# A change to a kernel

A Trainium2 kernel in raw Bass. Each change is traced through the code before it is run; then its result is given, and at the end why.

## The inputs

From the reference program:

~~~python
kernel_name = 'mk_gps_d1_gnn_r8_0906a6'
~~~

The reference program's inputs, by name, type and shape:

~~~text
x: float32 [12500, 256]
src: int32 [212500]
dst: int32 [212500]
L0_gnn_W1: float32 [256, 128]
L0_gnn_b1: float32 [128]
L0_gnn_W2: float32 [128, 256]
L0_gnn_b2: float32 [256]
L0_mix_W_qk: float32 [2, 256, 256]
L0_mix_b_qk: float32 [2, 256]
L0_mix_W_v: float32 [256, 256]
L0_mix_b_v: float32 [256]
L0_mix_gamma: float32 [256]
L0_mix_beta: float32 [256]
L0_ffn_attention_mask: float32 [8, 1, 1, 512]
L0_ffn_wr: float32 [256, 1]
L0_ffn_br: float32 [1]
L0_ffn_w1: float32 [256, 1024]
L0_ffn_b1: float32 [1024]
L0_ffn_w2: float32 [1024, 256]
L0_ffn_b2: float32 [256]
~~~

## The kernel

This version passes the check below. Parts that the changes do not touch are left out, as marked.

~~~python
import concourse.bass as bass
from concourse import mybir
from contextlib import ExitStack
import math
def gps_layer_kernel(nc, x, src, dst, W1, b1, W2, b2, W_qk, b_qk, W_v, b_v, gamma, beta, attention_mask, wr, br,
                     w1, fb1, w2, fb2, out):
    f32, bf16, i32, i16 = mybir.dt.float32, mybir.dt.bfloat16, mybir.dt.int32, mybir.dt.int16
    ALU, ACT, AX = mybir.AluOpType, mybir.ActivationFunctionType, mybir.AxisListType
    ds = bass.ds
    P = 128
    N, D = x.shape
    F = W1.shape[1]
    HID = w1.shape[1]
    E = src.shape[0]
    TILES = math.ceil(N / P)
    TWOS = TILES // 2
    LAST = N - (TILES - 1) * P
    KD, KH = D // P, HID // P
    HALF = 8
    PAIR = 2 * HALF
    PAIRS = 4 * math.ceil(math.ceil(E / (PAIR * P)) / 4)
# ... lines 22 to 32 left out
    CHUNKS = PAIRS * PAIR
# ... lines 34 to 39 left out
    UNITS = PAIRS // UNIT // DEG_GROUPS
    ALL_UNITS = PAIRS // UNIT
    LANES = UNIT * PAIR // LANE
    TABLE1_PARTS = [(g * GROUP, (g + 1) * GROUP) for g in range(GROUPS - 1)]
    TABLE1_PARTS += [(TILES - GROUP, TILES - GROUP // 2), (TILES - GROUP // 2, TILES)]
    CTL_TILE = 4 * ROW // F
    KSEL = max(1, int(0.5 * N)) - 1
    EPS = 1e-5
    assert D == KD * P and F == P and HID == KH * P and GROUPS * GROUP == TILES and PAIRS <= P
    assert DEG_GROUPS * UNITS * UNIT == PAIRS and 1 < DEG_GROUPS < GROUPS - 2
    assert LEAD < XT_BUFS and 4 * ROW + 26 * PAIRS <= F * TILES and UNITS <= GROUP and ALL_UNITS % 2 == 0 and UNITS + GROUP <= ALL_UNITS and SUB >= WIN
    assert 0 < EDGES_IN_LAST <= ROW and PAD_NODE >= N and 2 * TWOS == TILES and 2 < TWOS
    assert HALF < LAST_CHUNKS and PAIRS % 2 == 0 and TILES // 2 + 1 < PAIRS // 2 - 1
    ctx = ExitStack()
    with ctx:
        def sb(name, shape, dt=f32):
            return ctx.enter_context(nc.sbuf_tensor(name, shape, dt))
        def sem(name):
            return ctx.enter_context(nc.semaphore(name))
        table = [nc.dram_tensor(f"table{i}", [TILES * P, F], f32).ap() for i in range(2)]
        base_rows = nc.dram_tensor("base_rows", [TILES * P, D], f32).ap()
        xs = sb("xs", [P, TILES, D])
        acc = sb("acc", [P, TILES + 1, F])
        indices = sb("indices", [P, CHUNKS + 2 * SETS * PAIR])
        src_idx = indices[:, 0:CHUNKS // 2].bitcast(i16)
        dst_of = indices[:, CHUNKS // 2:CHUNKS].bitcast(i16)
        idx_now = indices[:, CHUNKS:CHUNKS + 2 * SETS * PAIR].bitcast(i32).rearrange("p (a c) -> p a c", a=2)
        folded = sb("folded", [P, KD * F + (KD + 3) * D + 2 * P])
# ... lines 68 to 73 left out
        gW1 = folded[:, 0:KD * F].rearrange("p (k f) -> p k f", k=KD)
        Pmix, rest = folded[:, KD * F:KD * (F + D)].rearrange("p (k d) -> p k d", k=KD), KD * (F + D)
        gW2, crow, wrrow = (folded[:, rest + i * D:rest + (i + 1) * D] for i in range(3))
        from_base, below_base = (folded[:, rest + 3 * D + i * P:rest + 3 * D + (i + 1) * P] for i in range(2))
        b1row = sb("b1row", [P, F])
# ... lines 79 to 83 left out
        base_col = sb("base_col", [P, 2 * PAIRS])
        sm = sb("sm", [P, 64])
        ARENA = 12160
        arena = sb("arena", [P, ARENA])
        at = [0]
        def carve(*dims, dt=f32, start=None):
            if start is not None:
                at[0] = start
            n = math.prod(dims)
            words = n if dt not in (bf16, i16) else n // 2
            v = arena[:, at[0]:at[0] + words]
            at[0] += words
            assert at[0] <= ARENA, at[0]
            if dt != f32:
                v = v.bitcast(dt)
            names = " ".join("abcd"[:len(dims)])
            sizes = {"abcd"[i]: dims[i] for i in range(len(dims))}
            return v if len(dims) == 1 else v.rearrange(f"p ({names}) -> p {names}", **sizes)
        oh_r = carve(OH_BUFS, LANES, SUB * LANE, dt=bf16, start=0)
        oh_q = carve(OH_BUFS, LANES, WIN * LANE, dt=bf16)
        wide_r = carve(2, HALF, SUB, dt=bf16, start=0)
        wide_q = carve(2, HALF, SUBS * TILES, dt=bf16)
# ... lines 106 to 114 left out
        ones_row = carve(P)[0:1, :]
        mean_of = carve(P)
        statsA = carve(GROUP, 6)
        mean2, ssq, dif = carve(GROUP), carve(GROUP), carve(GROUP)
        iota_n = carve(P)
# ... lines 120 to 131 stand in the diff
        En = carve(2, KD, P)
        behind_En = at[0]
        GT = carve(KD, D, start=of_keys)
        lam = carve(KD, D)
# ... lines 136 to 143 stand in the diff
        x1 = carve(D)
        ln = carve(D)
        base = carve(D)
        aggs = carve(F)
        H = carve(KH, P)
# ... lines 149 to 162 left out
        before = carve(TILES)
        selw = carve(TILES)
        zer = carve(TILES)
        selection_end = at[0]
        assert selection_end <= PAIR * F and PAIRS % 2 == 0
# ... lines 168 to 174 left out
        acc_slots = TILES * F // (HG * D)
        arena_slots = (ARENA - selection_end) // (HG * D)
        SLOTS = acc_slots + 2 + arena_slots
        assert SLOTS == STEPS and indices.shape[1] == HG * D and folded.shape[1] == HG * D
# ... lines 179 to 182 left out
        in_arena = arena[:, ARENA - arena_slots * HG * D:ARENA].rearrange("p (s j d) -> p s j d", s=arena_slots, j=HG)
# ... lines 184 to 187 left out
        rrow = accf[0:1, 4 * ROW:4 * ROW + 26 * PAIRS].rearrange("p (r n) -> p r n", r=13)
        low_row = rrow[:, 5, PAIRS:PAIRS + ALL_UNITS]
        low_of = carve(ALL_UNITS, start=ARENA - PAIRS)
        steps32 = carve(SUBS * TILES, start=ARENA - PAIRS - SUBS * TILES)
        stats = sb("stats", [P, 6])
# ... lines 193 to 199 stand in the diff
        pDeg = bank[7]
        both = wts
        ramp2 = bank[7][:, 0:2 * P]
        def h1_slot(n):
            return bank[XT_BUFS + n % H1_SLOTS][:, 0:F]
        s_tail_zero = sem("x_tail_zeroed")
# ... lines 206 to 243 left out
        s_gath = [[sem(f"gathered{h}_{k}") for k in range(HALF // 2)] for h in range(4)]
        s_S = [[sem(f"S_ready{i}_{h}") for h in range(2)] for i in range(2)]
        s_sum = [[sem(f"visit_summed{i}_{h}") for h in range(2)] for i in range(2)]
        s_fl = [[sem(f"visit_added{i}_{h}") for h in range(2)] for i in range(2)]
        s_xb = [sem(f"extra_base_ready{i}") for i in range(2)]
        s_xS = [sem(f"extra_S_ready{i}") for i in range(2)]
        s_xsum = [sem(f"extra_visit_summed{i}") for i in range(2)]
        s_xfl = [sem(f"extra_visit_added{i}") for i in range(2)]
# ... lines 252 to 260 left out
        s_mE = sem("mix_exps_ready")
        s_mET = sem("mix_exps_transposed")
        s_mEe = sem("mix_exps_evacuated")
        s_mG = sem("mix_sums_ready")
# ... lines 265 to 270 stand in the diff
        s_aggs = sem("agg_scaled")
        s_dxn = sem("ff_xn_ready")
        s_dT = sem("ff_first_transposed")
        s_dTe = sem("ff_first_evacuated")
# ... lines 275 to 302 left out
        def bc(ap, shape):
            return ap.broadcast_to(shape)
        own_table = "the kernel's own control table holds no other"
        def within(eng, value, least, most):
            return eng.snap(nc.s_assert_within(value, least, most, skip_runtime_bounds_check_because=own_table))
        def control_words(engine_type, g, first, n):
            _, words = nc.values_load_multi_w_load_instructions(
                ctl[0:1, ds(g, 1), first:first + n].rearrange("p a c -> p (a c)"), engines=[engine_type], min_val=0,
                max_val=(1 << 31) - 1, skip_runtime_bounds_check_because=own_table)
            return words
        def places(eng, word):
            return [(within(eng, (word >> (16 * h + 7)) & (P - 1), 0, TILES - 1),
                     within(eng, (word >> (16 * h)) & (P - 1), 0, P - 1)) for h in range(2)]
        def next_turns(eng, word):
            return [within(eng, (word >> (16 + 8 * h)) & (P - 1), 0, P - 1) for h in range(2)]
        def stage(eng, word, k):
            rel = eng.snap(word >> (8 * k))
            return within(eng, rel & 0x7F, 0, TILES - 1), eng.snap((rel >> 7) & 1)
        def extra_steps(eng, engine_type, g, word):
            begin = nc.values_load(ctl[0:1, ds(g, 1), 3:4].rearrange("p a c -> p (a c)"), engines=[engine_type],
                                   min_val=0, max_val=2 * (TILES + 1) * PAIRS)
            begin = eng.snap(begin)
            windows = [within(eng, (word >> (8 * h)) & 0xFF, 1, TILES) for h in range(2)]
            return [(begin, windows[0]), (eng.snap(begin + windows[0] + 1), windows[1])]
        @block.sync
        def _(sp):
# ... lines 329 to 346 left out
            sp.dma_start(xs[0:LAST, TILES - 1, :], x[(TILES - 1) * P:N, :]).then_inc(s_xtail, 16)
# ... lines 348 to 359 left out
            for first, past in TABLE1_PARTS:
                sp.wait_ge(s_hAe, past)
                sp.dma_start(table_t[0][:, first:past, :], acc[:, first:past, :]).then_inc(s_tab1, 16)
            with sp.Fori(0, TILES) as t:
                sp.wait_ge(s_fin, t + 1)
                sp.dma_start(table_t[1][:, ds(t, 1), :], acc[:, ds(t, 1), :]).then_inc(s_tab2, 16)
# ... lines 366 to 369 left out
            with sp.Fori(0, TILES) as t:
                sp.wait_ge(s_base, t + 1)
                sp.dma_start(base_t[:, ds(t, 1), :], base.rearrange("p (a d) -> p a d", a=1)).then_inc(s_basew, 16)
# ... lines 373 to 400 left out
        def _(pool):
# ... lines 402 to 415 left out
            pool.affine_select(out=below_base[:, :], in_=below_base[:, :], compare_op=ALU.is_ge, fill=0.0, base=P - 2,
                               pattern=[[-1, P]], channel_multiplier=-1).then_inc(s_masks, 1)
            pool.iota(steps32, [[1, SUBS * TILES]], base=0, channel_multiplier=0,
                      allow_small_or_imprecise_dtypes=True).then_inc(s_const, 1)
            pool.iota(lanes32, [[1, SUB], [0, LANE]], base=0, channel_multiplier=0,
# ... lines 421 to 423 left out
            pool.tensor_scalar(q_by_lane, lanes32[:, 0:WIN * LANE], float(SUB), None, ALU.mult).then_inc(s_const, 1)
# ... lines 425 to 428 left out
            def next_indices(gg):
                pool.tensor_copy(idx_now[:, gg % 2, :], src_idx[:, gg * SETS * PAIR:(gg + 1) * SETS * PAIR])\
                    .then_inc(s_idx, 1)
            def gather_layer(layer):
                for gg in range(sets):
                    pool.wait_ge(s_idx, layer * sets + gg + 1)
                    for i in range(SETS):
                        for h in range(2):
                            pool.wait_ge(s_sum[layer][h], gg * SETS + i + 1)
                            quarter = 2 * (i % 2) + h
                            real = HALF if gg * SETS + i < PAIRS - 1 else min(HALF, LAST_CHUNKS - h * HALF)
                            for k in range(real):
                                c = i * PAIR + h * HALF + k
                                pool.indirect_dma_start(
                                    ring[:, quarter * HALF + k, :], None, table[layer],
                                    bass.IndirectOffsetOnAxis(ap=idx_now[:, gg % 2, c:c + 1], axis=0),
                                ).then_inc(s_gath[quarter][k // 2], 16)
                        if i == 1 and gg + 1 < sets:
                            next_indices(gg + 1)
            pool.wait_ge(s_eTe, 2 * (PAIR // 4))
# ... lines 449 to 455 left out
        def _(act):
            act.dma_start(gW1[:, :, :], W1.rearrange("(k p) f -> p k f", p=P)).then_inc(s_w1, 16)
            for e in range(2):
                for b in range(PAIR // 4):
                    i = e * (PAIR // 4) + b
                    act.wait_ge(s_eT, i + 1)
                    view = bank[i % 2][:, 0:4 * PAIRS].rearrange("p (c g) -> p g c", g=PAIRS)
                    to = (dst_of if e == 0 else src_idx)[:, 0:CHUNKS].rearrange("p (g c) -> p g c", c=PAIR)
                    act.activation(to[:, :, 4 * b:4 * b + 4], view, ACT.Copy).then_inc(s_eTe, 1)
            def evacuate_x(n):
# ... lines 466 to 468 left out
                act.activation(xTA[:, n % XT_BUFS, :], bank[n % XT_BUFS][:, 0:D], ACT.Copy).then_inc(s_TAe, 1)
# ... lines 470 to 489 left out
                if n >= behind:
                    evacuate_h1(n - behind)
                    if (n - behind) % GROUP == GROUP // 3 and (n - behind) // GROUP + 1 < GROUPS:
                        deviations((n - behind) // GROUP + 1)
# ... lines 494 to 500 stand in the diff
                act.wait_ge(s_mG, t + 1)
                for j in range(2):
                    tile = 2 * t + j if isinstance(t, int) else act.snap(t * 2 + j)
                    last = act.activation(xn[:, j, :], xs[:, ds(tile, 1), :].rearrange("p a d -> p (a d)"), ACT.Identity,
                                          bias=nmr[:, ds(tile, 1)], scale=rstd[:, ds(tile, 1)])
                last.then_inc(s_mxn, 1)
                act.wait_ge(s_mT, t + 1)
                act.activation(xT.rearrange("p k n -> p (k n)"), pT[:, :], ACT.Copy).then_inc(s_mTe, 1)
                act.wait_ge(s_mb, t + 1)
                act.activation(sm[:, 22:24], sm[:, 20:22], ACT.Exp)
                for k in range(KD):
                    last = act.activation(ET[:, k, 0:n], pK[:, 2 * k * P:2 * k * P + n], ACT.Exp, bias=sm[:, 24 + k:25 + k],
                                          accum_out=sm[:, 26 + k:27 + k])
                last.then_inc(s_mE, 1)
                act.wait_ge(s_mET, t + 1)
                act.activation(En.rearrange("p j k n -> p (j k n)"), pE[:, :], ACT.Copy).then_inc(s_mEe, 1)
# ... lines 517 to 522 stand in the diff
            act.wait_ge(s_m3, 2)
            act.activation(sm[:, 34:36], sm[:, 32:34], ACT.Sqrt, bias=epscol[:, 0:1]).then_inc(s_m2, 1)
            act.wait_ge(s_m1, 4)
            act.activation(Pmix[:, :, :].rearrange("p k d -> p (k d)"), pG[:, :], ACT.Copy).then_inc(s_m2, 1)
            act.wait_ge(s_mixed, 1)
            def ff_xn(t):
                act.activation(xnD, xs[:, ds(t, 1), :].rearrange("p a d -> p (a d)"), ACT.Identity,
                               bias=nmr[:, ds(t, 1)], scale=rstd[:, ds(t, 1)]).then_inc(s_dxn, 1)
            def ff_of_tile(t, following):
                act.wait_ge(s_dT, t + 1)
                act.activation(T3.rearrange("p k n -> p (k n)"), pT[:, 0:3 * P], ACT.Copy).then_inc(s_dTe, 1)
# ... lines 534 to 538 left out
                act.activation(T3[:, 0:KD, :].rearrange("p k n -> p (k n)"), pT[:, 0:D], ACT.Copy).then_inc(s_lTe, 1)
# ... lines 540 to 546 left out
            with act.Fori(0, TILES - 1) as t:
                ff_of_tile(t, act.snap(t + 1))
# ... lines 549 to 558 left out
        def _(pe):
            pe.wait_ge(s_const, 5)
            pe.wait_ge(s_w1, 16)
            for k in range(KD):
                last = nc.tensor.matmul(bank[4][:, 0:F], mean_of, gW1[:, k, :], start=(k == 0), stop=(k == KD - 1))
            last.then_inc(s_mean, 1)
            def transpose_edges(e):
                pe.wait_ge((s_rowsf, s_srcf)[e], 1)
                rows = (dst_rows, src_rows)[e]
                for b in range(PAIR // 4):
                    i = e * (PAIR // 4) + b
                    if i >= 2:
                        pe.wait_ge(s_eTe, i - 1)
                    for c in range(4):
                        k = 4 * b + c
                        last = nc.tensor.transpose(bank[i % 2][:, c * PAIRS:(c + 1) * PAIRS],
# ... lines 575 to 578 left out
            for i in range(4):
                last = nc.tensor.transpose(bank[6][0:1, i * P:i * P + PAIRS], rng[0:PAIRS, i:i + 1],
# ... lines 581 to 583 left out
            nc.tensor.matmul(bank[6][:, 0:ALL_UNITS], ones_row, low_row, start=True, stop=True)\
              .then_inc(s_low, 1)
            nc.tensor.matmul(bank[6][:, P:P + 2 * PAIRS], ones_row, rrow[:, 12, :], start=True, stop=True)\
              .then_inc(s_low, 1)
            transpose_edges(1)
            pe.wait_ge(s_eTe, 2 * (PAIR // 4))
            pe.wait_ge(s_w1c, 1)
            def transposes_a(n):
# ... lines 592 to 597 left out
                for k in range(KD):
                    last = nc.tensor.transpose(bank[n % XT_BUFS][:, k * P:(k + 1) * P], xs[:, n, k * P:(k + 1) * P],
# ... lines 600 to 609 left out
            def first_columns(g):
                first = g * UNITS // 2
                n = ((g + 1) * UNITS - 1) // 2 - first + 1
                _, words = nc.values_load_multi_w_load_instructions(
                    cols_row[0:1, first:first + n], engines=[mybir.EngineType.PE], min_val=0, max_val=(1 << 31) - 1)
                cols = []
                for w in words:
                    w = pe.snap(w)
                    for col in (w & 0xFFF, w >> 12):
                        cols.append(pe.snap(nc.s_assert_within(
                            pe.snap(col), 0, SUBS * TILES - 1,
                            skip_runtime_bounds_check_because="the kernel's own table of columns holds no other")))
                return cols[g * UNITS % 2:]
            def degrees_of_unit(u, col):
                pe.wait_ge(s_oh, u + 1)
                window = pDeg[0:SUB, ds(col, WIN)]
                for c in range(UNIT * PAIR):
# ... lines 627 to 630 left out
            def degrees_in_full(gg, first, last_gg):
                for par in range(2):
                    pe.wait_ge(s_oh, gg * 2 + par + 1)
                    for c in range(HALF):
                        last = nc.tensor.matmul(pDeg[0:SUB, 0:SUBS * TILES], wide_r[:, par, c, :], wide_q[:, par, c, :],
                                                start=(first and par == 0 and c == 0),
                                                stop=(last_gg and par == 1 and c == HALF - 1))
# ... lines 638 to 648 left out
            with pe.Else():
                degrees_in_full(0, True, False)
                with pe.Fori(1, PAIRS - 1) as gg:
# ... lines 652 to 657 left out
                    transposes_a(n)
                if n >= LEAD:
                    h1_a(n - LEAD)
            def held(value):
                return value if isinstance(value, int) else pe.snap(value)
# ... lines 663 to 669 stand in the diff
                        before[k]()
                    if k >= chunks:
                        continue
# ... lines 673 to 691 stand in the diff
                pe.wait_ge(s_mxn, t + 1)
                for j in range(2):
                    for k in range(KD):
                        last = nc.tensor.transpose(pT[:, (2 * k + j) * P:(2 * k + j + 1) * P],
                                                   xn[:, j, k * P:(k + 1) * P], ident[:, :])
                last.then_inc(s_mT, 1)
            def mix_keys(t, e):
                if e == 0:
                    pe.wait_ge(s_mTe, t + 1)
                for k in range(KD):
                    last = nc.tensor.matmul(pK[:, 2 * e * P:2 * (e + 1) * P], Wk[:, k, e * P:(e + 1) * P], xT[:, k, :],
# ... lines 703 to 705 left out
            def mix_2(t):
                pe.wait_ge(s_mE, t + 1)
                for j in range(2):
                    for k in range(KD):
                        last = nc.tensor.transpose(pE[:, (j * KD + k) * P:(j * KD + k + 1) * P],
                                                   ET[:, k, j * P:(j + 1) * P], ident[:, :])
                last.then_inc(s_mET, 1)
            def mix_3(t):
                pe.wait_ge(s_mEe, t + 1)
                for k in range(KD):
                    for j in range(2):
                        last = nc.tensor.matmul(pG[:, k * D:(k + 1) * D], En[:, j, k, :], xn[:, j, :],
                                                start=(j == 0), stop=(j == 1))
# ... lines 719 to 725 stand in the diff
                gg1 = held(gg * 32 + 32)
                g1 = held(g + 1)
                _, extra = control_words(mybir.EngineType.PE, g, 1, 2)
                extra_visits(0, gg1, g, par, extra, last_pair)
                if mixing and par == 0:
                    visit(0, gg1, g1, 2 * par, {6: lambda: mix_1(gg)})
                    visit(0, gg1, g1, 2 * par + 1, {4: lambda: mix_keys(gg, 0), 6: lambda: mix_keys(gg, 1)})
                elif mixing:
                    visit(0, gg1, g1, 2 * par, {6: lambda: mix_2(gg)})
                    visit(0, gg1, g1, 2 * par + 1, {4: lambda: mix_3(gg)})
                else:
                    visit(0, gg1, g1, 2 * par, {}, last_pair)
                    visit(0, gg1, g1, 2 * par + 1, {}, last_pair)
            with pe.Fori(0, TILES // 2) as gg:
                for par in range(2):
                    pair_of_layer_1(gg, par, True)
            pe.wait_ge(s_m3, 1)
            for c in range(KD):
                for k in range(KD):
# ... lines 745 to 750 stand in the diff
                                               ident[:, :])
            last.then_inc(s_m1, 1)
            pe.wait_ge(s_m2, 1)
            for c in range(KD):
                for k in range(KD):
                    last = nc.tensor.matmul(pE[:, c * D:(c + 1) * D], GT[:, k, c * P:(c + 1) * P], Wv[:, k, :],
                                            start=(k == 0), stop=(k == KD - 1))
            last.then_inc(s_m1, 1)
            for par in range(2):
                pair_of_layer_1(TILES // 2, par, False)
            pe.wait_ge(s_m3, 3)
            for k in range(KD):
                for c in range(KD):
                    last = nc.tensor.matmul(pG[:, k * D:(k + 1) * D], WqT[:, c, k * P:(k + 1) * P], lam[:, c, :],
                                            start=(c == 0), stop=(c == KD - 1))
            last.then_inc(s_m1, 1)
            for c in range(KD):
                last = nc.tensor.matmul(pT[:, 0:D], bqb[:, c, :], lam[:, c, :], start=(c == 0), stop=(c == KD - 1))
            last.then_inc(s_m1, 1)
            with pe.Fori(TILES // 2 + 1, PAIRS // 2 - 1) as gg:
                for par in range(2):
                    pair_of_layer_1(gg, par, False)
            for par in range(2):
                pair_of_layer_1(PAIRS // 2 - 1, par, False, last_pair=(par == 1))
            pe.wait_ge(s_mixed, 1)
            pe.wait_ge(s_fw, 32)
            def ff_1(t):
                pe.wait_ge(s_dxn, t + 1)
                pe.wait_ge(s_aggs, t + 1)
                nc.tensor.transpose(pT[:, 0:P], aggs, ident[:, :])
                for k in range(KD):
                    last = nc.tensor.transpose(pT[:, (k + 1) * P:(k + 2) * P], xnD[:, k * P:(k + 1) * P], ident[:, :])
# ... lines 783 to 790 left out
            def ff_2(t):
                pe.wait_ge(s_ln, t + 1)
                for k in range(KD):
                    last = nc.tensor.transpose(pT[:, k * P:(k + 1) * P], ln[:, k * P:(k + 1) * P], ident[:, :])
                last.then_inc(s_lT, 1)
            def ff_hidden_of(t, first, past):
                if first == 0:
                    pe.wait_ge(s_lTe, t + 1)
                for h in range(first, past):
# ... lines 800 to 807 left out
            def ff_3_of(t, first, past):
                pe.wait_ge(s_H, t * 2 + (first // (KH // 2) + 1))
                for h in range(first, past):
# ... lines 811 to 818 left out
            def pair_of_layer_2(gg, par, last_pair=False):
                g = gg * 2 + par
                gg1 = held(gg * 32 + (32 + 32 * (PAIRS // 2)))
                g1 = held(g + 1)
                flags, extra = control_words(mybir.EngineType.PE, g, 1, 2)
                (t0, f0), (t1, f1) = (stage(pe, flags, k) for k in range(2))
                extra_visits(1, gg1, g, par, extra, last_pair)
                visit(1, gg1, g1, 2 * par,
                      {1: lambda: of_tile(f1, ff_3, t1, 0), 4: lambda: of_tile(f1, ff_3, t1, 1),
                       6: lambda: of_tile(f0, ff_1, t0)}, last_pair)
# ... lines 829 to 837 left out
            flags, = control_words(mybir.EngineType.PE, PAIRS, 1, 1)
# ... lines 839 to 855 left out
            for i in range(1 + len(ROUNDS)):
                pe.wait_ge(s_part, i + 1)
                nc.tensor.matmul(bank[2][:, 0:CAND], ones_m, part, start=True, stop=True).then_inc(s_cnt, 1)
# ... lines 859 to 865 left out
            nc.tensor.matmul(bank[4][:, 0:1], ones_m, sm[:, 51:52], start=True, stop=True).then_inc(s_cnt, 1)
        @block.vector
        def _(dve):
# ... lines 869 to 883 left out
            dve.wait_ge(s_eTe, PAIR // 4)
# ... lines 885 to 902 left out
            def scales_of_group(g):
# ... lines 904 to 907 left out
                dve.tensor_tensor(both[:, gs], rstd[:, gs], dinv[:, gs], ALU.mult).then_inc(s_both, 1)
# ... lines 909 to 966 left out
            def in_full(gg, first):
                for par in range(2):
                    if not first:
                        dve.wait_ge(s_ohu, gg * 2 + par - 1)
                    one_hots(((wide_r[:, par], r16, SUB), (wide_q[:, par], q32, SUBS * TILES)),
                             ds(gg * PAIR + par * HALF, HALF), HALF)
            def control_table():
# ... lines 974 to 997 left out
                link(dve.scalar_tensor_tensor(tmp_r, flag_r, 128.0, rel_r, ALU.mult, ALU.add))
                link(dve.scalar_tensor_tensor(done_w, tmp_r[:, 0:PAIRS + 1], 256.0, tmp_r[:, 1:PAIRS + 2], ALU.mult,
# ... lines 1000 to 1012 left out
                link(dve.scalar_tensor_tensor(both_r, cnt2[:, :, 1], 256.0, cnt2[:, :, 0], ALU.mult, ALU.add))
                link(dve.tensor_tensor(both_r, both_r, some_r, ALU.mult))
                link(dve.tensor_copy(words(2, PAIRS), both_r))
                link(dve.tensor_tensor(steps_r, cnt2[:, :, 0], cnt2[:, :, 1], ALU.add))
                link(dve.scalar_tensor_tensor(steps_r, steps_r, 2.0, some_r, ALU.add, ALU.mult))
# ... lines 1018 to 1027 left out
            with dve.Else():
                steps[0] = links_before
                dve.tensor_scalar(q32, q32, 1.0 / SUB, None, ALU.mult).then_inc(s_bn, 1)
                dve.wait_ge(s_bn, 1)
                in_full(0, True)
                with dve.Fori(1, PAIRS) as gg:
# ... lines 1034 to 1051 left out
            dve.memset(sm[:, 16:18], -3.0e38)
            dve.memset(sm[:, 18:20], 0.0)
            link(dve.memset(Gs, 0.0))
            dve.wait_ge(s_small, 16 * 11)
            dve.wait_ge(s_tab1, 16 * len(TABLE1_PARTS))
# ... lines 1057 to 1078 stand in the diff
                        base = sm[:, 61:62]
                        dve.tensor_copy(base, base_col[:, ds(g * 2 + h, 1)]).then_inc(s_xb[layer], 1)
# ... lines 1081 to 1102 stand in the diff
                dve.scalar_tensor_tensor(a, a, di, b1row[:, :], ALU.mult, ALU.add).then_inc(s_fin0, 1)
                dve.wait_ge(s_fin0, t + 1)
                dve.tensor_scalar(a, a, 0.0, di, ALU.max, ALU.mult).then_inc(s_fin, 1)
            def mix_1(t, n):
                k = [0]
# ... lines 1108 to 1112 left out
                step(dve.tensor_reduce(sm[:, 28:30], pK[:, :].rearrange("p (k n) -> p k n", k=KD)[:, :, 0:n], AX.X,
# ... lines 1114 to 1120 left out
            def mix_3(t):
                dve.wait_ge(s_mE, t + 1)
                dve.tensor_tensor(sm[:, 18:20], sm[:, 18:20], sm[:, 22:24], ALU.mult).then_inc(s_mch2, 1)
                dve.wait_ge(s_mch2, t + 1)
                dve.tensor_tensor(sm[:, 18:20], sm[:, 18:20], sm[:, 26:28], ALU.add)
                dve.wait_ge(s_mG, t + 2)
                for k in range(KD):
# ... lines 1128 to 1171 stand in the diff
                link(dve.bn_stats(stats2[:, c, :], lam[:, c, :]))
                link(dve.bn_aggr(mv[:, :], stats2[:, c, :]))
# ... lines 1174 to 1181 stand in the diff
            link(dve.tensor_tensor(sm[:, 36:38], sm[:, 36:38], sm[:, 34:36], ALU.mult))
            link(dve.tensor_tensor(sm[:, 36:38], sm[:, 10:12], sm[:, 36:38], ALU.subtract))
            for c in range(KD):
# ... lines 1185 to 1202 stand in the diff
            class Chain:
                PER = 7
                def __init__(self, k=0):
                    self.k = k
                def step(self, t, ins):
                    self.k += 1
                    assert self.k <= Chain.PER
                    ins.then_inc(s_dch, 1)
                    dve.wait_ge(s_dch, t * Chain.PER + self.k)
            def ff_1(t, ch):
                ch.step(t, dve.tensor_scalar(aggs, acc[:, ds(t, 1), :].rearrange("p a f -> p (a f)"), dinv[:, ds(t, 1)],
                                             None, ALU.mult))
                dve.sem_inc(s_aggs, 1)
                ch.step(t, dve.tensor_tensor(x1, xs[:, ds(t, 1), :].rearrange("p a f -> p (a f)"), crow[:, :],
                                             ALU.add))
                dve.sem_inc(s_passed, 1)
            def ff_norm(t, ch):
# ... lines 1220 to 1226 left out
                dve.tensor_scalar(ln, x1, mv[:, 0:1], sm[:, 41:42], ALU.subtract, ALU.mult).then_inc(s_ln, 1)
            def ff_route(t, ch):
                dve.wait_ge(s_ln, t + 1)
                dve.wait_ge(s_basew, t * 16 + 16)
                dve.tensor_tensor(base, x1, ln, ALU.add).then_inc(s_base, 1)
                dve.wait_ge(s_base, t + 1)
                ch.step(t, dve.tensor_tensor_reduce(out=x1, in0=ln, in1=wrrow[:, :], scale=1.0, scalar=0.0,
                                                    op0=ALU.mult, op1=ALU.add, accum_out=sm[:, 42:43]))
                ch.step(t, dve.tensor_tensor(sm[:, 43:44], sm[:, 42:43], brcol[:, :], ALU.add))
                dve.tensor_copy(wts[:, ds(t, 1)], sm[:, 43:44])
                assert ch.k == Chain.PER
            def ff_3(t):
                rows = xs[:, ds(t, 1), :].rearrange("p a f -> p (a f)")
# ... lines 1240 to 1242 left out
                dve.tensor_scalar(rows, rows, sm[:, 43:44], None, ALU.mult).then_inc(s_wd, 1)
            def ff_route_and_3(t):
                ff_route(t, Chain(Chain.PER - 2))
                ff_3(t)
            def pair_of_layer_2(g, last=False):
                g1, g3 = (g + 1, g + 3) if isinstance(g, int) else (dve.snap(g + 1), dve.snap(g + 3))
                now, flags, extra = control_words(mybir.EngineType.DVE, g, 0, 3)
# ... lines 1250 to 1272 stand in the diff
                for i, (b, n) in enumerate(ROUNDS):
                    for c in range((1 << n) - 1):
                        dve.memset(steps_of[:, i, c:c + 1].bitcast(i32), (c + 1) << b)
                link(dve.memset(zer, 0.0))
                link(dve.tensor_tensor_scan(lower, ident[:, :], bc(zer[:, 0:1], [P, P]), 0.0, ALU.add, ALU.add))
                link(dve.tensor_tensor(lower, lower, ident[:, :], ALU.subtract))
                link(dve.tensor_scalar(sm[:, 57:58], lower[:, LAST:LAST + 1], 1.0, 3.0e38, ALU.subtract, ALU.mult))
            pair_of_layer_2(0)
            with dve.Fori(1, PAIRS - 1) as g:
# ... lines 1282 to 1284 left out
            flags, = control_words(mybir.EngineType.DVE, PAIRS, 1, 1)
            (tend, _), (t1, f1) = (stage(dve, flags, k) for k in range(2))
            dve.wait_ge(s_fl[1][1], PAIRS)
            with dve.If(f1 > 0):
                ff_route_and_3(t1)
            def leftover(t, before):
                ch = Chain()
                ff_1(t, ch)
                if before is not None:
                    ff_3(before)
# ... lines 1295 to 1297 left out
            with dve.If(tend + 1 < TILES):
                with dve.Fori(tend + 1, TILES) as t:
# ... lines 1300 to 1303 left out
            link(dve.tensor_tensor(wts[:, TILES - 1:TILES], wts[:, TILES - 1:TILES], lower[:, LAST:LAST + 1], ALU.mult))
# ... lines 1305 to 1308 left out
            link(dve.tensor_scalar(sm[:, 55:56], bank[2][:, 0:1], float(KSEL), None, ALU.is_ge))
            link(dve.tensor_scalar(sm[:, 58:59], sm[:, 55:56], 2.0, -1.0, ALU.mult, ALU.add))
            link(dve.tensor_scalar(sm[:, 56:57], sm[:, 55:56], float(KSEL - (N - KSEL + 1)), float(N - KSEL + 1),
                                   ALU.mult, ALU.add))
            link(dve.tensor_scalar(ws, wts[:, :], sm[:, 58:59], None, ALU.mult))
            link(dve.tensor_tensor(ws[:, TILES - 1:TILES], ws[:, TILES - 1:TILES], lower[:, LAST:LAST + 1], ALU.mult))
            link(dve.tensor_tensor(ws[:, TILES - 1:TILES], ws[:, TILES - 1:TILES], sm[:, 57:58], ALU.add))
            for i, (b, n) in enumerate(ROUNDS):
                m = (1 << n) - 1
                link(dve.tensor_tensor(cand_i[:, 0:m], steps_of[:, i, 0:m].bitcast(i32), bc(key_i, [P, m]),
# ... lines 1319 to 1326 left out
                link(dve.tensor_scalar(cand[:, 0:m], bank[2][:, 0:m], sm[:, 56:57], 0.0, ALU.is_ge, ALU.add,
                                       accum_out=rb))
                link(dve.tensor_scalar(add_i, rb, float(1 << b), None, ALU.mult))
                link(dve.tensor_tensor(key_i, key_i, add_i, ALU.bitwise_or))
            link(dve.tensor_scalar(key, key, sm[:, 58:59], None, ALU.mult))
# ... lines 1332 to 1337 left out
            link(dve.tensor_copy(colsum, bank[2][:, 0:TILES]))
            link(dve.tensor_tensor_scan(before, colsum, zer, 0.0, ALU.add, ALU.add))
            link(dve.tensor_tensor(before, before, colsum, ALU.subtract))
            link(dve.tensor_tensor(before, before, bank[3][:, 0:TILES], ALU.add))
            link(dve.tensor_scalar(sm[:, 59:60], bank[4][:, 0:1], -1.0, float(KSEL), ALU.mult, ALU.add))
            link(dve.scalar_tensor_tensor(selw, before, sm[:, 59:60], eq, ALU.is_lt, ALU.mult))
# ... lines 1344 to 1357 left out
            for i in range(STEPS):
                dve.wait_ge(s_tl[i], 16)
                first = selected_rows(i)
                if i == STEPS - 1:
                    first.then_inc(s_tf, 1)
# ... lines 1363 to 1385 left out
~~~

## The check

Each version is built for the chip and then run in the instruction-level simulator with its race detector on. The run must end, and the outputs must be finite and agree with the reference within bounds. A version can fail by a data race, a semaphore race, a deadlock, NaN or inf, wrong values, a read of memory that it has not written, or a refusal by the build. The simulator fills memory that was never written with NaN and refuses most reads of bytes that still belong to an earlier tile.

## Change 1, to the kernel above

~~~diff
--- before.py
+++ after.py
@@ -120,12 +120,13 @@
         lanes32 = carve(SUB * LANE)
         assert at[0] <= ARENA - PAIRS - SUBS * TILES
         ring = carve(2 * PAIR, F, start=0)
-        S = carve(2, HALF, P)
+        S_even = carve(2, HALF, P)
         after_S = at[0]
-        Wk = carve(KD, D)
+        S_odd = carve(2, HALF, P, start=ARENA - 2 * HALF * P)
+        Wk = carve(KD, D, start=after_S)
         Wv = carve(KD, D)
-        Wq = carve(KD, D)
         xn = carve(2, D)
+        Wq = xn
         of_keys = at[0]
         xT = carve(KD, 2 * P)
         ET = carve(KD, 2 * P)
@@ -136,8 +137,11 @@
         WqT = carve(KD, D)
         assert at[0] == behind_En
         Gs = carve(KD, D)
+        bqb = Gs[:, 0, :].rearrange("p (k n) -> p k n", k=KD)
         bvrow = carve(D)
-        bqb = carve(KD, P)
+        assert at[0] <= ARENA - 2 * HALF * P
+        def S_of(layer, par, h):
+            return (S_odd if layer == 0 and par == 1 else S_even)[:, h]
         fw1 = carve(KD, HID, start=after_S)
         fw2 = carve(KH, D)
         xnD = gW1[:, :, :].rearrange("p k f -> p (k f)")
@@ -193,7 +197,9 @@
         stats2 = sb("stats2", [P, 2, 6])
         mv = sb("mv", [P, 2])
         bank = [ctx.enter_context(nc.psum_tensor(f"bank{i}", [P, 512], f32)) for i in range(8)]
-        visit_sum = [bank[0], bank[1]]
+        def visit_sum(layer, par, h):
+            first = par * F if layer == 0 else 0
+            return bank[h][:, first:first + F]
         pT, pK, pE, pG = bank[2], bank[3], bank[4], bank[5]
         pY1, pY = bank[3], bank[4]
         pH = [bank[5], bank[6]]
@@ -265,6 +271,7 @@
         s_mu = sem("mix_sums_added")
         s_mch2 = sem("mix_sum_chain")
         s_mz = sem("mix_weights_loaded")
+        s_wq = sem("query_weights_loaded")
         s_m1, s_m2, s_m3 = sem("lambda_pe"), sem("lambda_evacuated"), sem("lambda_dve")
         s_mixed = sem("mixer_folded")
         s_fw = sem("ff_weights_loaded")
@@ -494,7 +501,6 @@
             act.wait_ge(s_small, 16 * 11)
             act.wait_ge(s_tab1, 16 * len(TABLE1_PARTS))
             act.dma_start(Wk, W_qk[1].rearrange("(k p) e -> p k e", p=P)).then_inc(s_mz, 16)
-            act.dma_start(Wq, W_qk[0].rearrange("(k p) e -> p k e", p=P)).then_inc(s_mz, 16)
             act.dma_start(Wv, W_v.rearrange("(k p) e -> p k e", p=P)).then_inc(s_mz, 16)
             act.dma_start(bvrow, row(b_v)).then_inc(s_mz, 16)
             def mix(t, n):
@@ -517,6 +523,8 @@
             with act.Fori(0, TWOS - 1) as t:
                 mix(t, 2 * P)
             mix(TWOS - 1, P + LAST)
+            act.wait_ge(s_mG, TWOS + 1)
+            act.dma_start(Wq, W_qk[0].rearrange("(k p) e -> p k e", p=P)).then_inc(s_wq, 16)
             for i, (dsts, srcs) in enumerate(((GT, pT), (WqT, pK))):
                 act.wait_ge(s_m1, i + 1)
                 act.activation(dsts.rearrange("p k d -> p (k d)"), srcs[:, :], ACT.Copy).then_inc(s_m2, 1)
@@ -663,7 +671,8 @@
             def missing(quarter, k):
                 of_last = quarter * HALF - PAIR + k
                 return sum(c >= LAST_CHUNKS for c in (of_last, of_last + 1))
-            def sum_half(layer, h, quarter, gg1, before, last_pair):
+            def sum_half(layer, quarter, gg1, before, last_pair):
+                par, h = quarter // 2, quarter % 2
                 chunks = min(HALF, LAST_CHUNKS - h * HALF) if last_pair else HALF
                 for k in range(HALF):
                     if k in before:
@@ -673,19 +682,19 @@
                     if k % 2 == 0:
                         less = 16 * missing(quarter, k) * (layer + last_pair)
                         pe.wait_ge(s_gath[quarter][k // 2], held(gg1 - less) if less else gg1)
-                    last = nc.tensor.matmul(visit_sum[h][:, 0:F], S[:, h, k, :], ring[:, quarter * HALF + k, :],
+                    last = nc.tensor.matmul(visit_sum(layer, par, h), S_of(layer, par, h)[:, k, :], ring[:, quarter * HALF + k, :],
                                             start=(k == 0), stop=(k == chunks - 1))
                 return last
             def visit(layer, gg1, g1, quarter, before, last_pair=False):
                 h = quarter % 2
                 pe.wait_ge(s_S[layer][h], g1)
-                sum_half(layer, h, quarter, gg1, before, last_pair).then_inc(s_sum[layer][h], 1)
+                sum_half(layer, quarter, gg1, before, last_pair).then_inc(s_sum[layer][h], 1)
             def extra_visits(layer, gg1, g, par, word, last_pair=False):
                 with pe.If(word > 0):
                     for h, (begin, windows) in enumerate(extra_steps(pe, mybir.EngineType.PE, g, word)):
                         with pe.Fori(0, windows) as i:
                             pe.wait_ge(s_xS[layer], begin + i + 1)
-                            sum_half(layer, h, 2 * par + h, gg1, {}, last_pair).then_inc(s_xsum[layer], 1)
+                            sum_half(layer, 2 * par + h, gg1, {}, last_pair).then_inc(s_xsum[layer], 1)
                         pe.wait_ge(s_xS[layer], begin + windows + 1)
                         pe.sem_inc(s_xsum[layer], 1)
             def mix_1(t):
@@ -719,7 +728,7 @@
                 last.then_inc(s_mG, 1)
             pe.wait_ge(s_ctl, 1)
             pe.wait_ge(s_small, 16 * 11)
-            pe.wait_ge(s_mz, 16 * 4)
+            pe.wait_ge(s_mz, 16 * 3)
             pe.sem_inc(s_mG, 1)
             def pair_of_layer_1(gg, par, mixing, last_pair=False):
                 g = gg * 2 + par
@@ -745,6 +754,7 @@
                     last = nc.tensor.transpose(pT[:, k * D + c * P:k * D + (c + 1) * P], Gs[:, c, k * P:(k + 1) * P],
                                                ident[:, :])
             last.then_inc(s_m1, 1)
+            pe.wait_ge(s_wq, 16)
             for c in range(KD):
                 for k in range(KD):
                     last = nc.tensor.transpose(pK[:, c * D + k * P:c * D + (k + 1) * P], Wq[:, k, c * P:(c + 1) * P],
@@ -1057,22 +1067,22 @@
             for layer in range(2):
                 for h in range(2):
                     dve.sem_inc(s_sum[layer][h], 2)
-            def build(g, h, turn, base):
+            def build(layer, par, g, h, turn, base):
                 return dve.scalar_tensor_tensor(
-                    S[:, h], bc(dst_of[:, ds(g * PAIR + h * HALF, HALF)].rearrange("p (c a) -> p c a", a=1), [P, HALF, P]),
+                    S_of(layer, par, h), bc(dst_of[:, ds(g * PAIR + h * HALF, HALF)].rearrange("p (c a) -> p c a", a=1), [P, HALF, P]),
                     base, bc(ramp2[:, ds(turn, P)].rearrange("p (a n) -> p a n", a=1), [P, HALF, P]),
                     ALU.subtract, ALU.is_equal)
-            def build_main(layer, g, h, turn):
-                build(g, h, turn, base_col[:, ds(g * 2 + h, 1)]).then_inc(s_S[layer][h], 1)
-            def add(h, t, turn):
+            def build_main(layer, par, g, h, turn):
+                build(layer, par, g, h, turn, base_col[:, ds(g * 2 + h, 1)]).then_inc(s_S[layer][h], 1)
+            def add(layer, par, h, t, turn):
                 for k, mask in enumerate((from_base, below_base)):
                     a = acc[:, ds(t + k, 1), :].rearrange("p a f -> p (a f)")
-                    last = dve.scalar_tensor_tensor(a, visit_sum[h][:, 0:F], mask[:, ds(turn, 1)], a, ALU.mult, ALU.add)
+                    last = dve.scalar_tensor_tensor(a, visit_sum(layer, par, h), mask[:, ds(turn, 1)], a, ALU.mult, ALU.add)
                 return last
-            def add_main(layer, h, place, g3):
+            def add_main(layer, par, h, place, g3):
                 dve.wait_ge(s_sum[layer][h], g3)
-                add(h, *place).then_inc(s_fl[layer][h], 1)
-            def extra_visits(layer, g, at_places, word):
+                add(layer, par, h, *place).then_inc(s_fl[layer][h], 1)
+            def extra_visits(layer, par, g, at_places, word):
                 with dve.If(word > 0):
                     for h, (begin, windows) in enumerate(extra_steps(dve, mybir.EngineType.DVE, g, word)):
                         tile, turn = at_places[h]
@@ -1081,22 +1091,22 @@
                         dve.wait_ge(s_xb[layer], begin + 1)
                         dve.sem_inc(s_passed, 1)
                         with dve.Fori(0, windows) as i:
-                            build(g, h, turn, base).then_inc(s_xS[layer], 1)
+                            build(layer, par, g, h, turn, base).then_inc(s_xS[layer], 1)
                             dve.wait_ge(s_xsum[layer], begin + i + 1)
                             here = nc.s_assert_within(
                                 tile + i, 0, TILES - 1,
                                 skip_runtime_bounds_check_because="a window begins at or below a node of the graph")
-                            add(h, here, turn).then_inc(s_xfl[layer], 1)
+                            add(layer, par, h, here, turn).then_inc(s_xfl[layer], 1)
                             dve.wait_ge(s_xfl[layer], begin + i + 1)
                             dve.tensor_scalar(base, base, float(P), None, ALU.add).then_inc(s_xb[layer], 1)
                             dve.wait_ge(s_xb[layer], begin + i + 2)
                             dve.sem_inc(s_passed, 1)
-                        dve.memset(S[:, h], 0.0).then_inc(s_xS[layer], 1)
+                        dve.memset(S_of(layer, par, h), 0.0).then_inc(s_xS[layer], 1)
                         dve.sem_inc(s_xfl[layer], 1)
-            def first_builds(layer):
-                now, = control_words(mybir.EngineType.DVE, 0, 0, 1)
+            def builds_of_pair(layer, g):
+                now, = control_words(mybir.EngineType.DVE, g, 0, 1)
                 for h, (_, turn) in enumerate(places(dve, now)):
-                    build_main(layer, 0, h, turn)
+                    build_main(layer, g % 2, g, h, turn)
             def finish_layer_1(t):
                 a = acc[:, ds(t, 1), :].rearrange("p a f -> p (a f)")
                 di = dinv[:, ds(t, 1)]
@@ -1128,44 +1138,48 @@
                     last = dve.scalar_tensor_tensor(Gs[:, k, :], Gs[:, k, :], sm[:, 22 + k:23 + k],
                                                     pG[:, k * D:(k + 1) * D], ALU.mult, ALU.add)
                 last.then_inc(s_mu, 1)
-            def pair_of_layer_1(g, two, n, before, last=False):
-                g1, g3 = (g + 1, g + 3) if isinstance(g, int) else (dve.snap(g + 1), dve.snap(g + 3))
+            def pair_of_layer_1(g, par, two, n, before, last=False):
+                g1, g2, g3 = (g + 1, g + 2, g + 3) if isinstance(g, int) else [dve.snap(g + i) for i in (1, 2, 3)]
                 now, flags, extra = control_words(mybir.EngineType.DVE, g, 0, 3)
-                at_places, turns = places(dve, now), next_turns(dve, flags)
+                at_places = places(dve, now)
+                if not last:
+                    later, = control_words(mybir.EngineType.DVE, g2, 0, 1)
+                    turns = [turn for _, turn in places(dve, later)]
                 t0, f0 = stage(dve, flags, 0)
-                extra_visits(0, g, at_places, extra)
+                extra_visits(0, par, g, at_places, extra)
                 with dve.If(f0 > 0):
                     finish_layer_1(t0)
                 if before is not None:
                     mix_3(before)
-                add_main(0, 0, at_places[0], g3)
+                add_main(0, par, 0, at_places[0], g3)
                 if not last:
-                    build_main(0, g1, 0, turns[0])
+                    build_main(0, par, g2, 0, turns[0])
                 if n is not None:
                     mix_1(two, n)
                 dve.wait_ge(s_fl[0][0], g1)
-                add_main(0, 1, at_places[1], g3)
+                add_main(0, par, 1, at_places[1], g3)
                 if not last:
                     dve.wait_ge(s_fl[0][1], g1)
-                    build_main(0, g1, 1, turns[1])
-            first_builds(0)
-            pair_of_layer_1(0, 0, 2 * P, None)
-            pair_of_layer_1(1, None, None, None)
+                    build_main(0, par, g2, 1, turns[1])
+            builds_of_pair(0, 0)
+            builds_of_pair(0, 1)
+            pair_of_layer_1(0, 0, 0, 2 * P, None)
+            pair_of_layer_1(1, 1, None, None, None)
             with dve.Fori(1, TWOS - 1) as two:
-                pair_of_layer_1(dve.snap(two * 2), two, 2 * P, two - 1)
-                pair_of_layer_1(dve.snap(two * 2 + 1), None, None, None)
+                pair_of_layer_1(dve.snap(two * 2), 0, two, 2 * P, two - 1)
+                pair_of_layer_1(dve.snap(two * 2 + 1), 1, None, None, None)
             mix_3(TWOS - 2)
             dve.memset(ET[:, :, P + LAST:2 * P], 0.0)
-            pair_of_layer_1(TILES - 2, TWOS - 1, P + LAST, None)
-            pair_of_layer_1(TILES - 1, None, None, None)
+            pair_of_layer_1(TILES - 2, 0, TWOS - 1, P + LAST, None)
+            pair_of_layer_1(TILES - 1, 1, None, None, None)
             mix_3(TWOS - 1)
             dve.wait_ge(s_mu, TWOS)
             link(dve.reciprocal(sm[:, 18:20], sm[:, 18:20]))
             for c in range(KD):
                 last = dve.tensor_scalar(Gs[:, c, :], Gs[:, c, :], sm[:, 18 + c:19 + c], None, ALU.mult)
             last.then_inc(s_m3, 1)
+            dve.wait_ge(s_m1, 3)
             dve.tensor_copy(bqb, bc(sm[:, 12:14].rearrange("p (k a) -> p k a", a=1), [P, KD, P]))
-            dve.wait_ge(s_m1, 3)
             link(dve.tensor_tensor(lam, pE[:, :].rearrange("p (c d) -> p c d", c=KD),
                                    bc(bvrow.rearrange("p (a d) -> p a d", a=1), [P, KD, D]), ALU.add))
             for c in range(KD):
@@ -1174,8 +1188,7 @@
                 dve.tensor_copy(sm[:, 36 + c:37 + c], mv[:, 0:1])
                 link(dve.tensor_copy(sm[:, 32 + c:33 + c], mv[:, 1:2]))
             dve.sem_inc(s_m3, 1)
-            with dve.Fori(TILES, TILES + 1) as g:
-                pair_of_layer_1(g, None, None, None)
+            pair_of_layer_1(TILES, 0, None, None, None)
             dve.wait_ge(s_m2, 3)
             link(dve.reciprocal(sm[:, 34:36], sm[:, 34:36]))
             link(dve.tensor_tensor(sm[:, 34:36], sm[:, 34:36], sm[:, 8:10], ALU.mult))
@@ -1185,18 +1198,19 @@
                 last = dve.tensor_scalar(lam[:, c, :], lam[:, c, :], sm[:, 34 + c:35 + c], sm[:, 36 + c:37 + c],
                                          ALU.mult, ALU.add)
             last.then_inc(s_m3, 1)
-            with dve.Fori(TILES + 1, TILES + 2) as g:
-                pair_of_layer_1(g, None, None, None)
+            pair_of_layer_1(TILES + 1, 1, None, None, None)
             dve.wait_ge(s_m1, 5)
             dve.wait_ge(s_m2, 4)
             dve.tensor_tensor(crow[:, :], crow[:, :], pT[:, 0:D], ALU.add).then_inc(s_mixed, 1)
-            with dve.Fori(TILES + 2, PAIRS - 1) as g:
-                pair_of_layer_1(g, None, None, None)
-            pair_of_layer_1(PAIRS - 1, None, None, None, last=True)
+            with dve.Fori((TILES + 2) // 2, PAIRS // 2 - 1) as two:
+                for par in range(2):
+                    pair_of_layer_1(dve.snap(two * 2 + par), par, None, None, None)
+            for g in range(PAIRS - 2, PAIRS):
+                pair_of_layer_1(g, g % 2, None, None, None, last=True)
             flags, = control_words(mybir.EngineType.DVE, PAIRS, 1, 1)
             tend, _ = stage(dve, flags, 0)
             dve.wait_ge(s_fl[0][1], PAIRS)
-            first_builds(1)
+            builds_of_pair(1, 0)
             with dve.Fori(tend, TILES) as t:
                 finish_layer_1(t)
             dve.wait_ge(s_tab2, 16 * TILES)
@@ -1250,23 +1264,23 @@
                 at_places, turns = places(dve, now), next_turns(dve, flags)
                 (t0, f0), (t1, f1) = (stage(dve, flags, k) for k in range(2))
                 ch = Chain()
-                extra_visits(1, g, at_places, extra)
+                extra_visits(1, 0, g, at_places, extra)
                 with dve.If(f1 > 0):
                     ff_route(t1, Chain(Chain.PER - 2))
                 with dve.If(f0 > 0):
                     ff_1(t0, ch)
-                add_main(1, 0, at_places[0], g3)
+                add_main(1, 0, 0, at_places[0], g3)
                 if not last:
-                    build_main(1, g1, 0, turns[0])
+                    build_main(1, 0, g1, 0, turns[0])
                 with dve.If(f1 > 0):
                     ff_3(t1)
                 with dve.If(f0 > 0):
                     ff_norm(t0, ch)
                 dve.wait_ge(s_fl[1][0], g1)
-                add_main(1, 1, at_places[1], g3)
+                add_main(1, 0, 1, at_places[1], g3)
                 if not last:
                     dve.wait_ge(s_fl[1][1], g1)
-                    build_main(1, g1, 1, turns[1])
+                    build_main(1, 0, g1, 1, turns[1])
             def prepare_selection():
                 dve.memset(ones_m, 1.0)
                 dve.memset(part, 0.0)
~~~

### Trace

1. The diff in order.
 - Arena: `S` becomes `S_even`; `S_odd` is placed at `ARENA - 2 * HALF * P`. `Wq` becomes an alias of `xn`.
 - `bqb` becomes an alias of `Gs[:, 0, :]`; an assert and `S_of` are added.
 - `visit_sum(layer, par, h)` gives `bank[h]`, columns 0:128 for even pairs and 128:256 for odd pairs of layer 0.
 - New semaphore `s_wq`. ACT loads `Wq` after `mix(TWOS - 1)`, and `s_mz` is awaited at 16 * 3.
 - PE: `sum_half` picks S and the columns by parity; `s_wq` is awaited before the `Wq` transposes.
 - DVE: `build`, `add`, `add_main`, `extra_visits` take the parity; `first_builds` becomes `builds_of_pair`.
 - DVE `pair_of_layer_1` builds g+2 instead of g+1; two pairs are built up front; the `bqb` copy moves behind `s_m1` 3; the loops are regrouped by parity. Layer 2 passes parity 0.

2. Arena addresses. A [P, 512] bank holding `KD*D` words gives KD = 2, D = 256. `ring` is 0..4096, `S_even` 4096..6144, `Wk` to 6656, `Wv` to 7168, `xn` to 7680. `xT`, `ET`, `En` reach 8192, 8704, 9216. `GT`, `lam`, `WqT` start at 7680 and end at 9216, so `at[0] == behind_En` holds. `Gs` reaches 9728, `bvrow` 9984. `S_odd` starts at 12160 - 2048 = 10112, so the new assert holds with 128 words to spare.

3. Who else uses 10112..12160? `low_of` and `steps32` sit there, both for the degree phase, ahead of the first build, which follows `dve.wait_ge(s_tab1, ...)`. `fw1` and `fw2` take 4*HID words from 6144; with HID = 1024 they end at 10240. Their DMA lines are left out; the addresses reach 128 words into `S_odd`, and the loads likely come behind layer 1. The selection slots `in_arena` belong to the end of the kernel.

4. Is `Wq` over `xn` safe? The last readers of `xn` are PE's `mix_3` matmuls. `s_mG` receives 1 up front plus one per `mix_3`, TWOS in all, so ACT's `s_mG, TWOS + 1` is met only after the last. ACT's own writes to `xn` were awaited by PE through `s_mxn`. PE then waits `s_wq` 16 before transposing. `s_mz` now has three DMAs and the wait says 48. These agree, and no cycle arises, since PE's last `mix_3` needs nothing from `s_wq`.

5. Is `bqb` over `Gs` safe? Gs is last read by the first transposes, `s_m1` 1. The copy now follows `dve.wait_ge(s_m1, 3)`. PE reads `bqb` after `s_m3` 3, incremented behind it with linked instructions between. Closed.

6. S buffers under the new schedule. Start: builds of g = 0 and 1 put `s_S[0][h]` at 2. At g = 0 DVE waits `s_sum[0][0]` at 3 (2 given up front plus one sum), adds, then builds g = 2 in `S_even`. The sum of g = 0 is the only reader of `S_even[:, 0]`, so the overwrite is ordered. At g = 1 the same holds for `S_odd`. At g = 20: wait 23, sum of 20 complete, build 22. At g = PAIRS - 3 the build is for PAIRS - 1; the final two pass `last=True`. The counts reach PAIRS exactly. The regrouped Fori starts at (TILES + 2)//2 and ends before PAIRS//2 - 1, covering every pair between.

7. Extra visits. DVE overwrites the slot of g's own parity with windows, then memsets zero; PE waits `s_xS` for each window, then runs the main visit on zeros. The neighbour's slot is untouched. Layer 2 uses `S_even`, first built after `s_fl[0][1]` reaches PAIRS. No stale selector remains.

8. Now the PSUM side: what holds PE's writes for pair g+1 back while DVE reads pair g? Earlier, the build of g+1 for half h was issued on DVE behind the add of g for the same h, and `pe.wait_ge(s_S[layer][h], g1)` therefore kept PE out of `bank[h]` until those reads were over. With the change that wait is satisfied much sooner. For g = 0: PE finishes `visit` for half 0 (`bank[0]` columns 0:128) and half 1. It goes on to g = 1, half 0, waiting `s_S[0][0] >= 2`, already met by `builds_of_pair(0, 1)`.

9. Could another wait close this? The gather of pair 1 waits `s_sum[0][h] >= 2`, met by the up-front `sem_inc(..., 2)`, so `s_gath` does not depend on the add of pair 0. In general the gather of g+1 needs the sum of g-1. PE's `extra_visits` waits only if `word > 0`. PE never waits `s_fl` in the printed loops. In the mixing trips PE waits `s_mT`-chain semaphores, whose partners are ACT and DVE: at par 0 `mix_2`/`mix_3` of the odd pair wait `s_mE`, after DVE's `mix_1`. But `mix_2` stands at index 6 of the odd half 0, behind its first six matmuls. Those first six already write `bank[0]` columns 128:256. Within the non-mixing pairs (from `pair_of_layer_1(TILES // 2, ...)` on) there is no such wait at all.

10. Does this overlap matter with disjoint columns? Element-wise, the data are safe: the `start=True` of the odd pair clears only the written bits of the bank, and the even sum is complete, its bytes staying readable. But the Trainium skill's PSUM page says that two engines on the same bank and quadrant at once collide whatever the columns, TensorE write against VectorE read included, and asks for guarding by bank. Columns 0:128 and 128:256 of fp32 are bytes 0..511 and 512..1023, both inside one 2 KiB bank, all 128 partitions, hence all four quadrants. DVE's `add(0, 0, 0, ...)` does two reads of `bank[0]`, while PE's matmuls for pair 1 half 0 go to `bank[0]`. Nothing orders them in either direction. The same pairing exists in `bank[1]`, and between odd g and the next even pair: build g+1 follows the add of g-1 only.

11. Remaining places: `control_words(..., g2, ...)` reads at most row PAIRS - 1; `visit_sum` slices are fp32 [P, 128], legal for matmul output and as DVE's single PSUM tensor input. Register pressure from the extra control words cannot be formed from the printed lines.

12. Weighing: arena aliases, counts and semaphore totals all close. The open access is PE's matmul of pair g+1 into `bank[h]` against DVE's add of pair g out of the same bank, whose old guard by build order vanished with the two-ahead build. Numbers would stay right if only bytes were compared, so the forecast rests on the bank conflict being counted as a race, which the check does. It is met at the start of layer 1. A conflict is the expected first failure.

Verdict before the run: it fails with a data race (chance of passing: 17 in 100).

### Result

The version failed with a data race.

~~~text
PsumBankConflict: PSUM bank conflict (core 0): PE WRITE(bank0) and the earlier DVE READ(bank0) both use PSUM bank 0, partitions 0-31, and nothing orders them: the earlier instruction is DVE instruction #336 and engine PE is only synchronized with DVE instructions through #333.
Prior Instruction I-17520 : DVE TensorScalarPtr out=[dt.float32@acc_set:R[DVE_tmp_17518][[12672, 128], [1, 128]]] in=[dt.float32@bank0_set:[[512, 128], [1, 128]], dt.float32@folded_set:R[DVE_tmp_17525][[1792, 128], [1, 1]], dt.float32@acc_set:R[DVE_tmp_17518][[12672, 128], [1, 128]]] op0=AluOpType.mult reverse0=False op1=AluOpType.add reverse1=False apply_transpose=False is_tensor_scalar_addr=False is_scalar_tensor_tensor=True is_tensor_tensor_scan=False negate_second_output=False  update:S[visit_added0_0]++1
Current Instruction I-14811 :  PE Matmult wait:S[gathered2_0]>=R[PE_tmp_14663] out=[dt.float32@bank0_set+128:[[512, 128], [1, 128]]] in=[dt.float32@arena_set+2048:[[12160, 128], [1, 128]], dt.float32@arena_set+10112:[[12160, 128], [1, 128]]] start_tensor_calc=True stop_tensor_calc=False tile_size=(128, 128) tile_position=(0, 0) 
~~~

## Trying a fix

Steps 8 to 10: PE's matmul into `bank0_set+128`, reading S at `arena_set+10112`, meets DVE #336, an `add`; PE knows DVE only through #333. PE must wait for `s_fl` per half. Likewise `last=True` at `PAIRS - 2` drops the `s_fl[0][1]` wait protecting the next pair's `acc` reads.

~~~diff
--- before.py
+++ after.py
@@ -689,4 +689,6 @@
                 h = quarter % 2
                 pe.wait_ge(s_S[layer][h], g1)
+                if layer == 0:
+                    pe.wait_ge(s_fl[0][h], g1 - 1)
                 sum_half(layer, quarter, gg1, before, last_pair).then_inc(s_sum[layer][h], 1)
             def extra_visits(layer, gg1, g, par, word, last_pair=False):
@@ -1159,6 +1161,6 @@
                 dve.wait_ge(s_fl[0][0], g1)
                 add_main(0, par, 1, at_places[1], g3)
+                dve.wait_ge(s_fl[0][1], g1)
                 if not last:
-                    dve.wait_ge(s_fl[0][1], g1)
                     build_main(0, par, g2, 1, turns[1])
             builds_of_pair(0, 0)
~~~

Pair g's matmuls into `bank[h]` now follow pair g-1's adds for that half; the wait is zero at g = 0. Those adds need only earlier sums, so no cycle appears, and two-ahead builds remain. Extra visits are already ordered by `s_xS`. The moved wait protects `acc` between the final two pairs. Risks are the register expression `g1 - 1` and an arena alias in left-out lines; neither looks more likely than a pass. Chance of passing: 80 in 100.

The patched version passed the check.

The pass confirms that the per-half `s_fl` wait removes the conflict; the patched version was not run on a chip. The patch cures the fault but gives up overlapping the next pair's sum with the same half's add. The moved DVE wait was not tested alone.

"PE must wait" is too strong as a rule, since sums in separate banks would not conflict either; the printed lines do not show that enough banks are free for that. "need only earlier sums" is false: half 1's add also stands behind `mix_1` in mixing pairs.

## Why change 1 failed

The deciding rule is in both the message and the Trainium skill's PSUM page: a bank and 32-partition quadrant is the unit, whatever the columns. Before the change, the build of g+1 stood behind the add of g, so the `s_S` wait also protected the bank.

The page measured this collision on trn2, with wrong read data, so a chip on which the two accesses overlap in time would be harmed too (this kernel not run there).

The second hazard has its own rule: a Vector instruction that reads what an earlier Vector instruction wrote needs a wait that is met only after that write, or an explicit drain between the two. No run showed this hazard by itself.

The trace in hindsight. The forecast was right, by the right cause: steps 8 to 10 found the lost build order and the shared bank. The arena sums recount: 10112 - 9984 = 128.

Step 12 is false where it says "The open access is" and names one only. The totals do match, but a wait is missing. Step 6 noted "the final two pass `last=True`" but not that the skipped `dve.wait_ge(s_fl[0][1], g1)` leaves pair PAIRS - 2's last `acc` write unawaited before pair PAIRS - 1 touches `acc`. The patched version restores that wait.

Step 9 misplaces two waits: `mix_2` and `mix_3` run on PE at par 1, not "at par 0", and PE's `mix_3` waits `s_mEe`, not `s_mE`; its conclusion about the first six matmuls stands.

Step 3 rested on left-out lines, both the loads and the uses of `low_of` and `steps32`. The failing run settled the bank doubt; the patched version then passed with the same arena layout. Register pressure in step 11 did not stop the build.

To carry over. When buffers are doubled so that a producer may run a step further ahead, list what the old wait also guarded: a PSUM result written while another engine may still read an earlier one needs its own bank, or other quadrants of the same bank, or an order behind the last reader, since its own columns are not enough, and a wait inside `if not last:` disappears for each iteration newly called last.
